# A change to a kernel

A Trainium2 kernel in raw Bass for eight cores. Each change is traced through the code before it is run; then its result is given, and at the end why.

## The inputs

The reference program's inputs, by name, type and shape, before any split over the cores:

~~~text
L0_attn_a_x: float32 [4, 2048, 256]
L0_attn_a_Wq: float32 [256, 256]
L0_attn_a_Wk: float32 [256, 256]
L0_attn_a_Wv: float32 [256, 256]
L0_attn_a_Wo: float32 [256, 256]
L0_attn_b_Wq: float32 [256, 256]
L0_attn_b_bq: float32 [256]
L0_attn_b_Wk: float32 [256, 256]
L0_attn_b_bk: float32 [256]
L0_attn_b_Wv: float32 [256, 256]
L0_attn_b_bv: float32 [256]
L0_ffn_W_r: float32 [256, 256]
L0_ffn_W_k: float32 [256, 256]
L0_ffn_W_v: float32 [256, 256]
L0_ffn_mu_r: float32 [256]
L0_ffn_mu_k: float32 [256]
~~~

## The kernel

This version passes the check below. Parts that the changes do not touch are left out, as marked.

~~~python
from collections import namedtuple
from contextlib import ExitStack
import concourse.bass as bass
from concourse import mybir
F32 = mybir.dt.float32
BF16 = mybir.dt.bfloat16
ALU = mybir.AluOpType
ACT = mybir.ActivationFunctionType
AX = mybir.AxisListType
P = 128
NCORES = 8
B, T, C = 4, 2048, 256
H, D = 16, 16
CH = C // P
BANK = 512
G = 4
HG = H // G
VW = 32
W = 64
# ... lines 20 to 22 left out
QW, SEG_TILES = 116, 5
QSEG = QW * SEG_TILES
L = 2 * QSEG
QT = 2 * SEG_TILES
QUARTER = T // 4
FAR_PART = T // 2 - QSEG
FAR_WIDTH, FAR_TILES = FAR_PART // 4, 4
FAR = 2 * FAR_PART
NK = FAR + L
# ... lines 32 to 50 stand in the diff
    return chunk.width * chunk.tiles
def wait_past(eng, semaphore, count):
    if count > 0:
        eng.wait_ge(semaphore, count)
def wait_last(eng, semaphores, n, each):
    for i, s in enumerate(semaphores):
        wait_past(eng, s, each * len(range(i, n, len(semaphores))))
def fill_values(eng, tiles):
# ... lines 59 to 74 stand in the diff
        return sum(it.on_vector for it in items[:n])
    seen, pairs = set(), []
    covered = set()
    for c, ch in enumerate(chunks):
# ... lines 79 to 84 left out
        return sum(len(p) for p in pairs_of[:c])
    def sb(name, shape, dt=F32):
        return memory.enter_context(nc.sbuf_tensor(f"{stage}_{name}", shape, dt))
    def sem(name):
        return ctx.enter_context(nc.semaphore(f"{stage}_{name}"))
    def psum(name, shape):
        return memory.enter_context(nc.psum_tensor(f"{stage}_{name}", shape, F32))
# ... lines 92 to 96 left out
        w_sb = [sb(f"w{n}_sb", [P, CH, C]) for n in "qkv"]
# ... lines 98 to 104 left out
    power = sb("power", [P, NJ])
    eps = sb("eps", [P, NJ])
# ... lines 107 to 115 stand in the diff
    if x_tiles is None:
        x_loaded = [sem(f"x_loaded{i}") for i in range(X_BUFFERS)]
    if not loaded:
        w_loaded = sem("w_loaded")
# ... lines 120 to 131 left out
    pool_rest_done = sem("pool_rest_done")
    dve_rest_done = sem("dve_rest_done")
    mid_done = sem("mid_done")
    pool_low_done = sem("pool_low_done")
    dve_low_done = sem("dve_low_done")
# ... lines 137 to 142 stand in the diff
            return xt[0:ch.width, c % X_BUFFERS, 0:ch.tiles]
        return x_tiles[0:ch.width, ch.start // QW:ch.start // QW + ch.tiles]
    def wait_stored(eng, chunks_stored, more=0):
        wait_last(eng, parts_stored, sum(it.chunk < chunks_stored for it in items) + more, 16)
    def sync(sp, loads_after):
        def load_x(c):
            ch = chunks[c]
            sp.dma_start(rows_of(c), x_rows[ch.start:ch.start + size(ch)].rearrange(
                "(j p) c -> p j c", p=ch.width)).then_inc(x_loaded[c % X_BUFFERS], 16)
# ... lines 152 to 159 stand in the diff
        for c, ch in enumerate(chunks):
            if x_tiles is None and c + X_BUFFERS < len(chunks):
                sp.wait_ge(xn_done, c + 1)
                load_x(c + X_BUFFERS)
            for i, it in enumerate(of_chunk[c], -len(of_chunk[c])):
                if it.on_vector:
                    sp.wait_ge(dve_low_done, on_dve(it.n) + 1)
                else:
                    sp.wait_ge(pool_low_done, on_pool(it.n) + 1)
                dst, at = (q_parts, ch.start - first_query) if it.which == 0 else (k_parts, ch.start)
                sp.dma_start(dst[:, it.half * P:(it.half + 1) * P, at:at + size(ch)].rearrange("s p t -> p s t"),
                             parts[:, it.n % slots, :, 0:size(ch)]).then_inc(parts_stored[it.n % slots], 16)
                if (c, i) in loads_after:
                    loads_after[c, i]()
    def norm(gp, c):
        ch = chunks[c]
        tiles = (slice(0, ch.width), c % 2, slice(0, ch.tiles))
# ... lines 177 to 182 left out
    def pool_first(gp, c):
# ... lines 184 to 191 stand in the diff
            gp.wait_ge(high_done, it.n + 1)
            gp.tensor_tensor(rest[:, it.n % 4, 0:cols], full[:, it.n % 4, 0:cols],
                             parts[:, it.n % slots, 0, 0:cols], ALU.subtract).then_inc(pool_rest_done, 1)
        def take_mid(it):
            cols = size(chunks[it.chunk])
            gp.wait_ge(mid_done, it.n + 1)
            gp.tensor_tensor(parts[:, it.n % slots, 2, 0:cols], rest[:, it.n % 4, 0:cols],
# ... lines 199 to 211 stand in the diff
            dve.wait_ge(x_loaded[c % X_BUFFERS], 16 * (c // X_BUFFERS + 1))
# ... lines 213 to 223 left out
        ch = chunks[c]
# ... lines 225 to 231 left out
    def vector_first(dve, c):
# ... lines 233 to 236 left out
        statistics(dve, c)
# ... lines 238 to 243 stand in the diff
                    if items[it.n - 4].on_vector:
                        dve.wait_ge(dve_low_done, on_dve(it.n - 3))
# ... lines 246 to 252 left out
            own = [it for it in of_chunk[c] if it.on_vector]
            for it in own:
                dve.wait_ge(high_done, it.n + 1)
                dve.tensor_tensor(rest[:, it.n % 4, 0:size(ch)], full[:, it.n % 4, 0:size(ch)],
                                  parts[:, it.n % slots, 0, 0:size(ch)], ALU.subtract).then_inc(dve_rest_done, 1)
            for r in pairs_of[c]:
                dve.wait_ge(v_ready, r + 1)
                for a, (slot, part, _, rows) in enumerate(pairs[r][1]):
                    at = slice(part, part + rows)
                    op = dve.tensor_tensor(v_sb[at, slot, :, 0:D], pV[at, r % 2, a].rearrange("p (h d) -> p h d", d=D),
                                           v_bias[at].rearrange("p (h d) -> p h d", d=D), ALU.add)
                op.then_inc(v_done, 1)
            if c + 2 < len(chunks):
                normal(dve, c + 2)
            for it in own:
                dve.wait_ge(mid_done, it.n + 1)
                dve.tensor_tensor(parts[:, it.n % slots, 2, 0:size(ch)], rest[:, it.n % 4, 0:size(ch)],
                                  parts[:, it.n % slots, 1, 0:size(ch)], ALU.subtract).then_inc(dve_low_done, 1)
    def scalar(act):
        def copy_T(c):
            ch = chunks[c]
            for h in range(CH):
# ... lines 275 to 277 left out
        def high(it):
            cols = size(chunks[it.chunk])
            act.wait_ge(full_done, it.n + 1)
            wait_past(act, parts_stored[it.n % slots], 16 * (it.n // slots))
            act.activation(parts[:, it.n % slots, 0, 0:cols], full[:, it.n % 4, 0:cols], ACT.Copy
                           ).then_inc(high_done, 1)
        def mid(it):
            cols = size(chunks[it.chunk])
            if it.on_vector:
                act.wait_ge(dve_rest_done, on_dve(it.n) + 1)
            else:
# ... lines 289 to 300 stand in the diff
                copy_T(c + 1)
            for it in its[1:]:
                mid(it)
    def tensor(pe):
# ... lines 305 to 314 left out
        if not loaded:
# ... lines 316 to 323 stand in the diff
                mm.then_inc(qk_ready, 1)
            if c + 1 < len(chunks):
                transpose(c + 1)
            for r in pairs_of[c]:
                wait_past(pe, v_done, r - 1)
                for a, (_, part, row, rows) in enumerate(pairs[r][1]):
                    for h in range(CH):
                        mm = pe.matmul(pV[part:part + rows, r % 2, a], xnT[:, h, row:row + rows], w_sb[2][:, h],
                                       start=(h == 0), stop=(h == CH - 1))
                mm.then_inc(v_ready, 1)
    def wait_psum_read(pe):
# ... lines 335 to 344 stand in the diff
KEY_TILES = [(i * FAR_WIDTH, FAR_WIDTH) for i in range(2 * FAR_TILES)] + [(FAR + i * QW, QW) for i in range(QT)]
FIRST_TILE = (2 * FAR_TILES, FAR_TILES, 0)
# ... lines 347 to 358 left out
UNITS = [u for n in range(len(TURNS)) for u in units_of(n)]
STARTS = [next(i for i, u in enumerate(UNITS) if u.turn == n) for n in range(len(TURNS))]
CHUNK_ENDS = [i for i, u in enumerate(UNITS) if u.last]
# ... lines 362 to 367 left out
        first = KEY_TILES[FIRST_TILE[s]][0]
        end = FAR_PART if s == EXTRA else FAR + (s * SEG_TILES + i + 1) * QW
        parts = -(-(end - first) // BANK)
# ... lines 371 to 377 left out
PIECES = [pieces_of(n) for n in range(len(TURNS))]
# ... lines 379 to 383 left out
    out, spent, done = [], 0, 0
    for u, cost in enumerate(unit_cost):
        rate = max([(needed[n] - spent) / sum(unit_cost[u:end + 1]) for n, end in due.items() if end >= u] + [0])
        target, first = spent + rate * cost, done
# ... lines 388 to 400 left out
    out, place = [], lead
    for at in range(steps):
# ... lines 403 to 409 left out
    flipped = bank[0:rows, 0:cols]
# ... lines 411 to 429 left out
def project_and_attend_full(nc, stage, consts, ident, identb, q_extra, k_extra, project_into, load_later, q_parts,
                            k_parts, v_sb, o_rows):
    with ExitStack() as ctx:
        def sb(name, shape, dt=F32):
            return ctx.enter_context(nc.sbuf_tensor(f"{stage}_{name}", shape, dt))
        def sem(name):
            return ctx.enter_context(nc.semaphore(f"{stage}_{name}"))
# ... lines 437 to 449 left out
        weights = sb("weights", [QW, len(LOCAL_TURNS), 2, ROWS])
# ... lines 451 to 454 left out
        flipped = sb("flipped", [ROWS, 2, QW])
# ... lines 456 to 462 left out
        q_local = sb("q_local", [FULL_ROWS, 2, H, QSEG], BF16)
        k_local = sb("k_local", [FULL_ROWS, H, NK - FAR_PART], BF16)
        pS = psum("pS", [P, 2, 2, BANK])
        pM = psum("pM", [P, RING_BANKS, BANK])
        pO = psum("pO", [P, BANK])
        ident_loaded = sem("ident_loaded")
# ... lines 469 to 475 stand in the diff
        maxes_set = sem("maxes_set")
        s_ready = sem("s_ready")
        p_ready = sem("p_ready")
        p_used = sem("p_used")
        ring_ready = sem("ring_ready")
        ring_read = sem("ring_read")
        negmax_done = sem("negmax_done")
        split_step = sem("split_step")
# ... lines 484 to 489 left out
        N_C, N_QK = 4, 7
# ... lines 491 to 507 stand in the diff
                            {STARTS[n] - MAX_STEPS + 1: [n] for n in range(1, len(TURNS))}, steps, lead)
# ... lines 509 to 515 left out
        def divided(i):
# ... lines 517 to 519 left out
            first = s * SEG_TILES + tile0
            out = o_rows[0:QW, first:first + tiles, g * HG * D:(g + 1) * HG * D].rearrange("p j (h d) -> p j h d", d=D)
# ... lines 522 to 532 stand in the diff
            eng.wait_ge(split_step, done + 2)
            eng.tensor_copy(max_parts[:, 1], max_rest[:, 0]).then_inc(split_step, 1)
            eng.wait_ge(split_step, done + 3)
            eng.tensor_tensor(max_rest[:, 1], max_rest[:, 0], max_parts[:, 1], ALU.subtract).then_inc(split_step, 1)
            eng.wait_ge(split_step, done + 4)
            eng.tensor_copy(max_parts[:, 2], max_rest[:, 1]).then_inc(split_step, 1)
# ... lines 539 to 579 stand in the diff
        @block.gpsimd
        def _(pool):
# ... lines 582 to 587 left out
            def merge(k, i, place):
# ... lines 589 to 601 left out
                pool.tensor_tensor(inv[:, 0:tiles], merged[:, 0:tiles, :, D:D + 1], power[:, 0:tiles], ALU.pow
# ... lines 603 to 624 stand in the diff
        def _(pe):
# ... lines 626 to 629 left out
            projection.wait_psum_read(pe)
# ... lines 631 to 644 stand in the diff
                                   start=False, stop=True)
                mm.then_inc(ring_ready, 1)
# ... lines 647 to 649 left out
            def turn_sums(bank, i):
                tiles = Q_CHUNKS[UNITS[CHUNK_ENDS[i]].chunk][1]
                pe.wait_ge(o_copied, i + 1)
# ... lines 653 to 659 stand in the diff
                if use.kind == "piece":
# ... lines 661 to 665 left out
                elif use.kind == "turn":
# ... lines 667 to 672 stand in the diff
                wait_past(pe, p_ready, 2 * (u - 1) + pair + 1)
                for a in range(2):
                    h = 2 * pair + a
                    mm = pe.matmul(pS[0:rows, pair, a, unit.lo:unit.width], keys(g * HG + h, key, rows),
                                   queries(s, g * HG + h, unit.start + unit.lo, unit.width - unit.lo),
                                   start=True, stop=not unit.diagonal)
                    if unit.diagonal:
                        mm = pe.matmul(pS[0:rows, pair, a, unit.lo:unit.lo + QW], identb[0:QW, 0:QW], mask_k[0:QW, 0:QW],
                                       start=False, stop=True)
                mm.then_inc(s_ready, 1)
# ... lines 683 to 698 left out
            for at, uses in enumerate(uses_at):
                pieces = [use for use in uses if use.kind == "piece"]
                if at < len(UNITS):
                    if at == 0:
                        for use in pieces[:EARLY]:
# ... lines 704 to 715 stand in the diff
                    values(at - 1)
# ... lines 717 to 743 left out
        def _(dve):
# ... lines 745 to 762 left out
            def weigh(bank, place, i):
# ... lines 764 to 774 left out
                if i == local_ends[-1]:
# ... lines 776 to 780 left out
                    dve.reciprocal(inv[:, 0:tiles], merged[:, 0:tiles, :, D:D + 1]).then_inc(last_step, 1)
                    dve.wait_ge(last_step, 2)
# ... lines 783 to 791 stand in the diff
                projection.vector_first(dve, c)
# ... lines 793 to 828 left out
        def sb(name, shape, dt=F32):
            return ctx.enter_context(nc.sbuf_tensor(f"{stage}_{name}", shape, dt))
        def sem(name):
            return ctx.enter_context(nc.semaphore(f"{stage}_{name}"))
# ... lines 833 to 852 left out
        pS = psum("pS", [P, 2, HG, 2 * P])
# ... lines 854 to 859 left out
        max_loaded = sem("max_loaded")
        s_ready = sem("s_ready")
        p_ready = sem("p_ready")
        o_ready = sem("o_ready")
        ring_ready = sem("ring_ready")
        ring_read = sem("ring_read")
        negmax_done = sem("negmax_done")
        split_step = sem("split_step")
        o_copied = sem("o_copied")
        inv_done = sem("inv_done")
        N_QK = 12
# ... lines 871 to 876 left out
        lead_pieces = sorted(BAND_PIECES, key=lambda p: p[1])
        first_late = next(i for i, (_, t) in enumerate(lead_pieces) if (t + 2) * P + W > LAST_CHUNK)
        lead = len(lead_pieces) + 1
# ... lines 880 to 921 left out
            def store_max(g):
                sp.wait_ge(split_step, 4 * g + 4)
                for s in range(3):
                    row = BAND_ROWS - 3 + s
                    sp.dma_start(q_op[row:row + 1, g * HG:(g + 1) * HG].rearrange("r h (t q) -> r (h t) q", q=P),
                                 max_parts[:, s]).then_inc(max_loaded, 16)
# ... lines 928 to 983 left out
            def scores(at, g, j):
                lo, hi = (P if j == 0 else 0), (P + LAST_Q if j == BT - 1 else 2 * P)
                edge = 0 if j == 0 else 2 if j == BT - 1 else 1
                wait_past(pe, p_ready, at - 1)
                for h in range(HG):
                    pe.matmul(pS[:, at % 2, h, lo:hi], identb[:], mask_k[:, edge, lo:hi], start=True, stop=False)
                    mm = pe.matmul(pS[:, at % 2, h, lo:hi], k_op[:, g * HG + h, j * P:(j + 1) * P],
                                   q_op[:, g * HG + h, (j - 1) * P + lo:(j - 1) * P + hi], start=False, stop=True)
                mm.then_inc(s_ready, 1)
# ... lines 993 to 1107 left out
def mix(nc, ctx, early, memory, stage, ident, x_tiles, o_rows, wo_sb, wr_sb, wk_sb, wv_sb, mu, out_rows, v_next):
    chunks = LOCAL_CHUNKS
    NC = len(chunks)
    def sb(name, shape, of=memory):
        return of.enter_context(nc.sbuf_tensor(f"{stage}_{name}", shape, F32))
    def sem(name):
        return ctx.enter_context(nc.semaphore(f"{stage}_{name}"))
# ... lines 1115 to 1129 left out
    xnT = sb("xnT", [P, CH, 1 + L])
# ... lines 1131 to 1165 left out
        first = chunks[c].start // QW
        return slice(first, first + chunks[c].tiles)
    pairs = [(c, n, ch.start // QW + 2 * n) for c, ch in enumerate(chunks) for n in range(ch.tiles // 2)]
    of_chunk = [[r for r, pair in enumerate(pairs) if pair[0] == c] for c in range(NC)]
    def pairs_before(c):
        return sum(len(rs) for rs in of_chunk[:c])
    def sync(sp):
        if out_rows is not None:
            for r, (c, n, tile) in enumerate(pairs):
                sp.wait_ge(x2_done, r + 1)
                sp.dma_start(out_rows[tile * QW:(tile + 2) * QW].rearrange("(j p) c -> p j c", p=QW),
                             x_tiles[0:QW, tile:tile + 2]).then_inc(x_stored, 16)
            sp.wait_ge(x_stored, 16 * len(pairs))
# ... lines 1179 to 1224 left out
        at = tiles_of(c)
# ... lines 1226 to 1236 left out
        at = tiles_of(c)
# ... lines 1238 to 1387 left out
    def wait_psum_read(pe):
        pe.wait_ge(xnT_done, 2 * NC)
        pe.wait_ge(gate_done, len(pairs))
        pe.wait_ge(prod_done, len(pairs))
    return Mix(sync, pool, residual, normal, vector, scalar, tensor, wait_rows, wait_psum_read)
# ... lines 1393 to 1399 stand in the diff
    with ExitStack() as ctx:
        def sb(name, shape, dt=F32, of=ctx):
            return of.enter_context(nc.sbuf_tensor(name, shape, dt))
# ... lines 1403 to 1410 stand in the diff
        wo_sb, wr_sb, wk_sb, wv_sb, *wb_sb = w_sb = [sb(f"{n}_sb", [P, CH, C]) for n in names]
# ... lines 1412 to 1414 left out
        mask_q = sb("mask_q", [P, 3, 2, 2 * P])
# ... lines 1416 to 1422 stand in the diff
            sp.dma_start(x_mid[:], x[FAR:NK].rearrange("(j p) c -> p j c", p=QW)).then_inc(loaded, 16)
# ... lines 1424 to 1437 left out
        def project_local(*memory):
            return project(*memory, "proj_b", ident, None, x_mid, [*wb_sb, qk_bias, v_bias], True, LOCAL_CHUNKS, 0, L, 4,
                           q_parts, k_parts, v_band, V_BAND)
        with ExitStack() as values:
            v_far = sb("v_far", [P, len(KEY_TILES), H, VW], F32, values)
            project_and_attend_full(nc, "full", consts, ident, identb, q_extra, k_extra, project_all, load_later,
                                    q_parts, k_parts, v_far, o_rows)
        v_band = sb("v_band", [P, BT, H, VW])
# ... lines 1446 to 1456 left out
    extra = 0 if inner else 1
    return np.concatenate([*far, *local, local[extra]]), extra
def constants(core):
# ... lines 1460 to 1462 left out
        parts = []
# ... lines 1464 to 1468 left out
    eye = np.eye(P, dtype=np.float32)
# ... lines 1470 to 1481 stand in the diff
    for i in range(3):
# ... lines 1483 to 1488 left out
        key = t * P - W + c
        return masked((c[None, :] >= p[:, None]) & (c[None, :] - p[:, None] <= P) & ((key >= 0) & (key < L))[None, :])
    def band_k(j):
        key = j * P - W + p
        valid = (c[None, :] >= p[:, None]) & (c[None, :] - p[:, None] <= P) & ((key >= 0) & (key < L))[:, None]
        return masked(valid)
    unmerged = np.zeros((QW, 2), np.float32)
# ... lines 1496 to 1501 stand in the diff
        "band_q": np.stack([np.stack([band_q(t), band_q(t + 1)], 1) for t in (0, 2, BT - 2)], 1).astype(np.float32),
# ... lines 1503 to 1513 left out
        return nc.dram_tensor(name, a.shape, _mybir.dt.from_np(a.dtype), kind="ExternalInput").ap()
# ... lines 1515 to 1525 left out
    consts = {n[6:]: given(n, a) for n, a in per_core[0].items() if n.startswith("const_")}
# ... lines 1527 to 1535 left out
~~~

## The check

Each version is built for the chip and then run in the instruction-level simulator with its race detector on. The run must end, and the outputs must be finite and agree with the reference within bounds. A version can fail by a data race, a semaphore race, a deadlock, NaN or inf, wrong values, a read of memory that it has not written, or a refusal by the build. The simulator fills memory that was never written with NaN and refuses most reads of bytes that still belong to an earlier tile.

## Change 1, to the kernel above

~~~diff
--- before.py
+++ after.py
@@ -32,19 +32,25 @@
 NT = NK + QSEG
 EXTRA = 2
 Chunk = namedtuple("Chunk", "start width tiles")
-Projection = namedtuple("Projection", "sync pool_first pool vector_first vector scalar tensor wait_stored wait_psum_read wait_done")
+Projection = namedtuple("Projection", "sync pool_first pool vector_first vector scalar tensor wait_stored wait_psum_read "
+                                      "wait_strips wait_computed wait_done")
 LOCAL_CHUNKS = [Chunk(0, QW, 2), Chunk(2 * QW, QW, 4), Chunk(6 * QW, QW, 4)]
-ALL_CHUNKS = [Chunk(NK, QW, 3), Chunk(NK + 3 * QW, QW, 2), Chunk(0, FAR_WIDTH, 4), Chunk(FAR_PART, FAR_WIDTH, 4),
+ALL_CHUNKS = [Chunk(NK, QW, 2), Chunk(NK + 2 * QW, QW, 3), Chunk(0, FAR_WIDTH, 4), Chunk(FAR_PART, FAR_WIDTH, 4),
               Chunk(FAR, QW, 3), Chunk(FAR + 3 * QW, QW, 2), Chunk(FAR + QSEG, QW, 3), Chunk(FAR + QSEG + 3 * QW, QW, 2)]
-EXTRA_CHUNKS = 3
+STRIP_CHUNKS = 3
+PART_SLOTS = 14
 Q_PART = [0, 0, 1, 1, 0, 2]
 K_PART = [0, 1, 0, 1, 2, 0]
 NPROD = len(Q_PART) * D
 Q_CHUNKS = [(0, 2), (2, 3)]
-STEPS = 3 * len(Q_CHUNKS)
+STEPS = 2 * len(Q_CHUNKS)
 NPOS = 3 * STEPS + 3
 FULL_ROWS = NPROD + NPOS + 3
 BAND_ROWS = NPROD + 3
+STRIP = P // HG
+STRIP_FIXED = D + len(Q_CHUNKS)
+STRIP_ROWS = STRIP_FIXED + 1
+Strips = namedtuple("Strips", "queries keys query_fixed key_fixed")
 def product_rows(s):
     return slice(s, NPROD, len(Q_PART))
 def size(chunk):
@@ -59,16 +65,23 @@
     eng.memset(tiles[:, :, :, D:D + 1], 1.0)
     return eng.memset(tiles[:, :, :, D + 1:VW], 0.0)
 def project(nc, ctx, memory, wait_rows, stage, ident, x_rows, x_tiles, weights, loaded, chunks, first_query, end_key, slots,
-            q_parts, k_parts, v_sb, v_tiles):
+            q_parts, k_parts, v_sb, v_tiles, kept_parts=None, strips=None):
     n_rows = max(ch.start + size(ch) for ch in chunks)
     Item = namedtuple("Item", "n chunk which half on_vector")
     items = []
+    Strip = namedtuple("Strip", "n chunk which group")
+    in_strips = []
     for c, ch in enumerate(chunks):
         which = [w for w, of in enumerate((ch.start >= first_query, ch.start < end_key)) if of]
+        if strips is not None and c < STRIP_CHUNKS:
+            in_strips += [Strip(len(in_strips) + g, c, which[0], g) for g in range(G)]
+            continue
         kinds = [(w, m) for m in range(CH) for w in which]
         for i, (which, m) in enumerate(kinds):
             items.append(Item(len(items), c, which, m, i == 3))
     of_chunk = [[it for it in items if it.chunk == c] for c in range(len(chunks))]
+    strips_of = [[st for st in in_strips if st.chunk == c] for c in range(len(chunks))]
+    query_strips = sum(st.which == 0 for st in in_strips)
     def on_pool(n):
         return sum(not it.on_vector for it in items[:n])
     def on_dve(n):
@@ -107,9 +120,14 @@
     rstd = sb("rstd", [P, 2, NJ])
     xn = sb("xn", [P, 2, NJ, C])
     xnT = sb("xnT", [P, CH, n_rows])
-    full = sb("full", [P, 4, BANK])
-    rest = sb("rest", [P, 4, BANK])
-    parts = sb("parts", [P, slots, 3, BANK], BF16)
+    columns = max(size(ch) for ch in chunks)
+    full = sb("full", [P, 4, columns])
+    rest = sb("rest", [P, 4, columns])
+    parts = sb("parts", [P, slots, 3, columns], BF16) if kept_parts is None else kept_parts
+    if strips is not None:
+        w_strips = sb("w_strips", [P, 2, CH, G, HG, STRIP])
+        query_fixed = sb("query_fixed", [P, len(Q_CHUNKS), G])
+        key_fixed = sb("key_fixed", [P, FAR_PART])
     pT = psum("pT", [P, CH, BANK])
     pQK = psum("pQK", [P, 4, BANK])
     pV = psum("pV", [P, 2, 2, C])
@@ -137,6 +155,18 @@
     v_ready = sem("v_ready")
     v_done = sem("v_done")
     parts_stored = [sem(f"parts_stored{i}") for i in range(slots)]
+    if strips is not None:
+        fixed_loaded = sem("fixed_loaded")
+        w_strips_zero = sem("w_strips_zero")
+        w_strips_set = sem("w_strips_set")
+        strip_ready = sem("strip_ready")
+        query_strip_done = sem("query_strip_done")
+        key_strip_done = sem("key_strip_done")
+    def wait_strip(eng, n):
+        if n < query_strips:
+            eng.wait_ge(query_strip_done, n + 1)
+        else:
+            eng.wait_ge(key_strip_done, n - query_strips + 1)
     def rows_of(c):
         ch = chunks[c]
         if x_tiles is None:
@@ -152,8 +182,11 @@
         if x_tiles is None:
             load_x(0)
         if not loaded:
-            for w, src in zip((w_sb[1], w_sb[0], w_sb[2]), (weights[1], weights[0], weights[2])):
+            for w, src in zip(w_sb, weights):
                 sp.dma_start(w[:], src.rearrange("(h p) d -> p h d", p=P)).then_inc(w_loaded, 16)
+        if strips is not None:
+            sp.dma_start(query_fixed[:], strips.query_fixed).then_inc(fixed_loaded, 16)
+            sp.dma_start(key_fixed[:], strips.key_fixed).then_inc(fixed_loaded, 16)
         if x_tiles is None:
             for c in range(1, X_BUFFERS):
                 load_x(c)
@@ -184,8 +217,17 @@
         if c == 0:
             gp.memset(eps[:], EPS)
             gp.memset(power[:], -0.5).then_inc(const_set, 1)
+            if strips is not None:
+                gp.memset(w_strips[:], 0.0).then_inc(w_strips_zero, 1)
             gp.wait_ge(const_set, 1)
         norm(gp, c)
+        if c == 0 and strips is not None:
+            gp.wait_ge(w_loaded, 16 * len(w_sb))
+            gp.wait_ge(w_strips_zero, 1)
+            for w in range(2):
+                for h in range(CH):
+                    gp.tensor_copy(w_strips[:, w, h, :, :, 0:D], w_sb[w][:, h].rearrange("p (g j d) -> p g j d", g=G, d=D)
+                                   ).then_inc(w_strips_set, 1)
     def pool(gp):
         def take_high(it):
             cols = size(chunks[it.chunk])
@@ -199,13 +241,15 @@
                              parts[:, it.n % slots, 1, 0:cols], ALU.subtract).then_inc(pool_low_done, 1)
         for c in range(len(chunks)):
             mine = [it for it in of_chunk[c] if not it.on_vector]
-            take_high(mine[0])
+            if mine:
+                take_high(mine[0])
             for i in range(1, len(mine)):
                 take_high(mine[i])
                 take_mid(mine[i - 1])
             if c + 2 < len(chunks):
                 norm(gp, c + 2)
-            take_mid(mine[-1])
+            if mine:
+                take_mid(mine[-1])
     def statistics(dve, c):
         ch = chunks[c]
         if x_tiles is None:
@@ -238,6 +282,12 @@
         normal(dve, c)
     def vector(dve):
         for c, ch in enumerate(chunks):
+            for st in strips_of[c]:
+                if st.which == 1:
+                    dve.wait_ge(fixed_loaded, 32)
+                    dve.wait_ge(strip_ready, st.n + 1)
+                    dve.tensor_tensor(strips.keys[:, st.group, ch.start:ch.start + size(ch)], pQK[:, st.n % 4, 0:size(ch)],
+                                      key_fixed[:, ch.start:ch.start + size(ch)], ALU.add).then_inc(key_strip_done, 1)
             for it in of_chunk[c]:
                 dve.wait_ge(qk_ready, it.n + 1)
                 if it.n >= 4:
@@ -289,12 +339,23 @@
                 act.wait_ge(pool_rest_done, on_pool(it.n) + 1)
             act.activation(parts[:, it.n % slots, 1, 0:cols], rest[:, it.n % 4, 0:cols], ACT.Copy
                            ).then_inc(mid_done, 1)
+        def query_strip(st):
+            ch = chunks[st.chunk]
+            first = ch.start - chunks[0].start
+            act.wait_ge(fixed_loaded, 32)
+            act.wait_ge(strip_ready, st.n + 1)
+            act.activation(strips.queries[:, st.group, first:first + size(ch)], pQK[:, st.n % 4, 0:size(ch)], ACT.Identity,
+                           bias=query_fixed[:, st.chunk, st.group:st.group + 1], scale=0.25).then_inc(query_strip_done, 1)
         copy_T(0)
         for c in range(len(chunks)):
+            for st in strips_of[c]:
+                if st.which == 0:
+                    query_strip(st)
             its = of_chunk[c]
-            high(its[0])
-            high(its[1])
-            mid(its[0])
+            if its:
+                high(its[0])
+                high(its[1])
+                mid(its[0])
             for it in its[2:]:
                 high(it)
             if c + 1 < len(chunks):
@@ -316,8 +377,20 @@
             pe.wait_ge(w_loaded, 16 * len(w_sb))
         for c, ch in enumerate(chunks):
             pe.wait_ge(xnT_done, 2 * c + 2)
+            for st in strips_of[c]:
+                if st.n == 0:
+                    pe.wait_ge(w_strips_set, 2 * CH)
+                if st.n >= 4:
+                    wait_strip(pe, st.n - 4)
+                for h in range(CH):
+                    mm = pe.matmul(pQK[:, st.n % 4, 0:size(ch)],
+                                   w_strips[:, st.which, h, st.group].rearrange("p j d -> p (j d)"),
+                                   xnT[:, h, ch.start:ch.start + size(ch)], start=(h == 0), stop=(h == CH - 1))
+                mm.then_inc(strip_ready, 1)
             for it in of_chunk[c]:
                 wait_past(pe, full_done, it.n - 3)
+                if it.n < 4 and in_strips:
+                    wait_strip(pe, len(in_strips) - 4 + it.n)
                 for h in range(CH):
                     mm = pe.matmul(pQK[:, it.n % 4, 0:size(ch)], w_sb[it.which][:, h, it.half * P:(it.half + 1) * P],
                                    xnT[:, h, ch.start:ch.start + size(ch)], start=(h == 0), stop=(h == CH - 1))
@@ -335,10 +408,18 @@
         pe.wait_ge(xnT_done, 2 * len(chunks))
         pe.wait_ge(full_done, len(items))
         pe.wait_ge(v_done, len(pairs))
+    def wait_strips(eng):
+        wait_strip(eng, query_strips - 1)
+        wait_strip(eng, len(in_strips) - 1)
+    def wait_computed(eng):
+        eng.wait_ge(pool_low_done, on_pool(len(items)))
+        eng.wait_ge(dve_low_done, on_dve(len(items)))
+        eng.wait_ge(v_done, len(pairs))
     def wait_done(eng):
         wait_stored(eng, len(chunks))
         eng.wait_ge(v_done, len(pairs))
-    return Projection(sync, pool_first, pool, vector_first, vector, scalar, tensor, wait_stored, wait_psum_read, wait_done)
+    return Projection(sync, pool_first, pool, vector_first, vector, scalar, tensor, wait_stored, wait_psum_read, wait_strips,
+                      wait_computed, wait_done)
 Turn = namedtuple("Turn", "segment group")
 TURNS = [Turn(s, g) for s in (EXTRA, 1, 0) for g in range(G)]
 LOCAL_TURNS = [n for n, turn in enumerate(TURNS) if turn.segment != EXTRA]
@@ -469,7 +550,6 @@
         c_loaded = sem("c_loaded")
         later_loaded = sem("later_loaded")
         filled = sem("filled")
-        extra_loaded = [sem(f"extra_loaded{i}") for i in range(2)]
         k_loaded = [sem(f"k_loaded{i}") for i in range(2)]
         q_loaded = [[sem(f"q_loaded{s}{i}") for i in range(2)] for s in range(2)]
         max_loaded = sem("max_loaded")
@@ -491,17 +571,22 @@
         SPLIT_STEPS = 5
         FILL_SPLIT = 9
         HEADS = [(0, HG), (HG, H)]
-        def queries(s, h, first, width, rows=FULL_ROWS):
-            seg = q_extra[0:rows, 0] if s == EXTRA else q_local[0:rows, s]
-            return seg[:, h, first:first + width]
-        def keys(h, first, width, rows=FULL_ROWS):
-            return (k_extra[0:rows, h, first:first + width] if first < FAR_PART else
-                    k_local[0:rows, h, first - FAR_PART:first - FAR_PART + width])
+        def strip(h, maxima):
+            first = h % HG * STRIP
+            return slice(first, first + (STRIP_ROWS if maxima else STRIP_FIXED))
+        def queries(s, h, first, width, maxima=True):
+            if s == EXTRA:
+                return q_extra[strip(h, maxima), h // HG, first:first + width]
+            return q_local[0:FULL_ROWS if maxima else FULL_ROWS - 3, s, h, first:first + width]
+        def keys(h, first, width, maxima=True):
+            if first < FAR_PART:
+                return k_extra[strip(h, maxima), h // HG, first:first + width]
+            return k_local[0:FULL_ROWS if maxima else FULL_ROWS - 3, h, first - FAR_PART:first - FAR_PART + width]
         pS_banks = [pS[:, i // 2, i % 2] for i in range(4)]
         def lead_bank(i):
             i = i % LEAD_BANKS
             return pM[:, i] if i < RING_BANKS else pS_banks[i - RING_BANKS]
-        lead_pieces = sorted(PIECES[0], key=lambda p: p.head)
+        lead_pieces = PIECES[0]
         lead = len(lead_pieces) + 1
         steps = len(UNITS) + 2
         uses_at = ring_uses(dict(enumerate(spread_pieces())), {end + 2: [i] for i, end in enumerate(CHUNK_ENDS)},
@@ -522,11 +607,14 @@
             return out, merged[:, 0:tiles, :, 0:D], inv[:, 0:tiles].to_broadcast([QW, tiles, HG, D])
         finish_at = {STARTS[n] - MAX_STEPS: n for n in range(1, len(TURNS))}
         def splits_on_pool(n):
-            return 1 <= n < 2 * G
+            return n < 2 * G
+        def maxima_loaded(n):
+            return 16 * min(n, G) + 48 * max(n - G, 0)
         def split_maxima(eng, n, place):
             eng.wait_ge(ring_read, place + 1)
-            wait_past(eng, max_loaded, 48 * n)
-            done = SPLIT_STEPS * n
+            if n > G:
+                eng.wait_ge(max_loaded, maxima_loaded(n))
+            done = SPLIT_STEPS * (n - G)
             eng.tensor_copy(max_parts[:, 0], flipped[:, n % 2]).then_inc(split_step, 1)
             eng.wait_ge(split_step, done + 1)
             eng.tensor_tensor(max_rest[:, 0], flipped[:, n % 2], max_parts[:, 0], ALU.subtract).then_inc(split_step, 1)
@@ -539,41 +627,40 @@
         block = ctx.enter_context(nc.Block())
         @block.sync
         def _(sp):
-            def load_keys(dst, first, end, heads, signal):
+            def fix_keys(heads, signal):
                 lo, hi = heads
-                sp.dma_start(dst[NPROD:FULL_ROWS, lo:hi], consts["k_fixed"][:, first:end].rearrange(
-                    "r (a t) -> r a t", a=1).to_broadcast([NPOS + 3, hi - lo, end - first])).then_inc(signal, 16)
+                sp.dma_start(k_local[NPROD:FULL_ROWS, lo:hi], consts["k_fixed"][:, FAR_PART:NK].rearrange(
+                    "r (a t) -> r a t", a=1).to_broadcast([NPOS + 3, hi - lo, NK - FAR_PART])).then_inc(signal, 16)
+            def load_keys(heads, signal):
+                lo, hi = heads
                 for s in range(6):
-                    sp.dma_start(dst[product_rows(s), lo:hi], k_parts[K_PART[s], lo * D:hi * D, first:end].rearrange(
+                    sp.dma_start(k_local[product_rows(s), lo:hi], k_parts[K_PART[s], lo * D:hi * D, FAR_PART:NK].rearrange(
                         "(h d) t -> d h t", d=D)).then_inc(signal, 16)
-            def load_queries(dst, s, heads, signal):
+            def fix_queries(s, heads, signal):
                 lo, hi = heads
-                cols = slice(s * QSEG, (s + 1) * QSEG)
-                sp.dma_start(dst[NPROD:NPROD + NPOS, lo:hi], consts["q_fixed"][lo:hi, :, cols].rearrange(
-                    "h r t -> r h t")).then_inc(signal, 16)
+                sp.dma_start(q_local[NPROD:NPROD + NPOS, s, lo:hi], consts["q_fixed"][lo:hi, :, s * QSEG:(s + 1) * QSEG
+                    ].rearrange("h r t -> r h t")).then_inc(signal, 16)
+            def load_queries(s, heads, signal):
+                lo, hi = heads
                 for part in range(6):
-                    sp.dma_start(dst[product_rows(part), lo:hi], q_parts[Q_PART[part], lo * D:hi * D, cols].rearrange(
-                        "(h d) t -> d h t", d=D)).then_inc(signal, 16)
-            def load_extra_queries(i):
-                projection.wait_stored(sp, EXTRA_CHUNKS)
-                load_queries(q_extra[:, 0], EXTRA, HEADS[i], extra_loaded[i])
-            def load_extra_keys(i):
-                load_keys(k_extra, 0, FAR_PART, HEADS[i], extra_loaded[i])
+                    sp.dma_start(q_local[product_rows(part), s, lo:hi], q_parts[Q_PART[part], lo * D:hi * D,
+                        s * QSEG:(s + 1) * QSEG].rearrange("(h d) t -> d h t", d=D)).then_inc(signal, 16)
             def load_masks():
                 for dst, name in ((identb, "identb"), (mask_q, "mask_q"), (mask_k, "mask_k"), (unmerged, "unmerged")):
                     sp.dma_start(dst[:], consts[name]).then_inc(c_loaded, 16)
             sp.dma_start(ident[:], consts["ident"]).then_inc(ident_loaded, 16)
-            projection.sync(sp, {(0, -1): load_masks,
-                                 (EXTRA_CHUNKS, -1): lambda: load_extra_queries(0),
-                                 (EXTRA_CHUNKS + 1, -1): lambda: load_extra_keys(0),
-                                 (EXTRA_CHUNKS + 2, -1): lambda: load_extra_queries(1),
-                                 (EXTRA_CHUNKS + 3, -1): lambda: load_extra_keys(1)})
+            projection.sync(sp, {(STRIP_CHUNKS, -1): load_masks})
+            projection.wait_computed(sp)
+            for i in range(2):
+                fix_keys(HEADS[i], k_loaded[i])
+                fix_queries(1, HEADS[i], q_loaded[1][i])
             projection.wait_done(sp)
             for i in range(2):
-                load_keys(k_local, FAR_PART, NK, HEADS[i], k_loaded[i])
-                load_queries(q_local[:, 1], 1, HEADS[i], q_loaded[1][i])
+                load_keys(HEADS[i], k_loaded[i])
+                load_queries(1, HEADS[i], q_loaded[1][i])
             for i in range(2):
-                load_queries(q_local[:, 0], 0, HEADS[i], q_loaded[0][i])
+                fix_queries(0, HEADS[i], q_loaded[0][i])
+                load_queries(0, HEADS[i], q_loaded[0][i])
             sp.wait_ge(p_used, STARTS[G])
             loads = load_later(sp, later_loaded)
             sp.wait_ge(later_loaded, 16 * loads)
@@ -603,22 +690,25 @@
                                    ).then_inc(merge_done, 1)
                 pool.wait_ge(merge_done, 4 * k + 3)
                 pool.tensor_tensor(*divided(i), ALU.mult).then_inc(merge_done, 1)
-            def store_max(n):
+            def store_max(n, place):
                 s, g = TURNS[n]
-                pool.wait_ge(split_step, SPLIT_STEPS * (n + 1))
+                if s == EXTRA:
+                    pool.wait_ge(ring_read, place + 1)
+                    pool.dma_start(q_extra[STRIP_FIXED::STRIP, g].rearrange("r (t q) -> r t q", q=QW), flipped[:, n % 2]
+                                   ).then_inc(max_loaded, 16)
+                    return
+                pool.wait_ge(split_step, SPLIT_STEPS * (n - G + 1))
                 for part in range(3):
                     row = FULL_ROWS - 3 + part
-                    at = slice(row, row + 1)
-                    seg = q_extra[at, 0] if s == EXTRA else q_local[at, s]
-                    pool.dma_start(seg[:, g * HG:(g + 1) * HG].rearrange("r h (t q) -> r (h t) q", q=QW),
+                    pool.dma_start(q_local[row:row + 1, s, g * HG:(g + 1) * HG].rearrange("r h (t q) -> r (h t) q", q=QW),
                                    max_parts[:, part]).then_inc(max_loaded, 16)
-            store_max(0)
+            store_max(0, lead - 1)
             for uses in uses_at:
                 for use in uses:
                     if use.kind == "flip":
-                        if splits_on_pool(use.what):
+                        if use.what >= G and splits_on_pool(use.what):
                             split_maxima(pool, use.what, use.place)
-                        store_max(use.what)
+                        store_max(use.what, use.place)
                     elif use.kind == "turn" and use.what in local_ends:
                         merge(local_ends.index(use.what), use.what, use.place)
         @block.tensor
@@ -631,14 +721,14 @@
             def wait_loaded(s, first_group):
                 i = 0 if first_group else 1
                 if s == EXTRA:
-                    pe.wait_ge(extra_loaded[i], 2 * 16 * N_QK)
+                    projection.wait_strips(pe)
                 else:
                     pe.wait_ge(k_loaded[i], 16 * N_QK)
                     pe.wait_ge(q_loaded[s][i], 16 * N_QK)
             def piece_into(bank, p):
                 s, g = TURNS[p.turn]
-                h, rows = g * HG + p.head, FULL_ROWS - 3
-                mm = pe.matmul(bank[0:QW, 0:p.width], queries(s, h, p.tile * QW, QW, rows), keys(h, p.key, p.width, rows),
+                h = g * HG + p.head
+                mm = pe.matmul(bank[0:QW, 0:p.width], queries(s, h, p.tile * QW, QW, False), keys(h, p.key, p.width, False),
                                start=True, stop=not p.diagonal)
                 if p.diagonal:
                     mm = pe.matmul(bank[0:QW, p.width - QW:p.width], identb[0:QW, 0:QW], mask_q[0:QW, 0:QW],
@@ -653,7 +743,7 @@
                 for j in range(tiles):
                     mm = pe.transpose(bank[0:QW, j * P:(j + 1) * P], o_sb[:, j * QW:(j + 1) * QW], ident[:])
                 mm.then_inc(ring_ready, 1)
-            waited = {(EXTRA, True)}
+            waited = {(EXTRA, True), (EXTRA, False)}
             def use_ring(use):
                 wait_past(pe, ring_read, max(lead, use.place - RING_BANKS + 1))
                 bank = pM[:, use.place % RING_BANKS]
@@ -667,6 +757,15 @@
                     turn_sums(bank, use.what)
                 else:
                     flip_maxima(bank, use.what)
+            def scores_in_strips(u):
+                unit = UNITS[u]
+                g, (key, rows) = TURNS[unit.turn].group, KEY_TILES[unit.tile]
+                wait_past(pe, p_ready, 2 * u)
+                for h in range(HG):
+                    mm = pe.matmul(pS[0:rows, h // 2, h % 2, 0:unit.width], keys(g * HG + h, key, rows),
+                                   queries(EXTRA, g * HG + h, unit.start, unit.width), start=True, stop=True)
+                    if h % 2 == 1:
+                        mm.then_inc(s_ready, 1)
             def scores(u, pair):
                 unit = UNITS[u]
                 (s, g), (key, rows) = TURNS[unit.turn], KEY_TILES[unit.tile]
@@ -704,12 +803,17 @@
                             use_ring(use)
                         uses, pieces = uses[EARLY:], pieces[EARLY:]
                     if at in STARTS:
-                        pe.wait_ge(max_loaded, 48 * (UNITS[at].turn + 1))
+                        pe.wait_ge(max_loaded, maxima_loaded(UNITS[at].turn + 1))
                     cuts = [round(len(pieces) * f) for f in CUTS]
-                    scores(at, 0)
+                    in_strips = TURNS[UNITS[at].turn].segment == EXTRA
+                    if in_strips:
+                        scores_in_strips(at)
+                    else:
+                        scores(at, 0)
                     for use in pieces[:cuts[0]]:
                         use_ring(use)
-                    scores(at, 1)
+                    if not in_strips:
+                        scores(at, 1)
                     for use in pieces[cuts[0]:cuts[1]]:
                         use_ring(use)
                 if 1 <= at <= len(UNITS):
@@ -783,9 +887,12 @@
                     dve.tensor_tensor(*divided(i), ALU.mult)
             def take_maxima(bank, n, place):
                 dve.wait_ge(ring_ready, place + 1)
-                wait_past(dve, split_step, SPLIT_STEPS * (n - 1))
+                if n > G + 1:
+                    dve.wait_ge(split_step, SPLIT_STEPS * (n - 1 - G))
+                elif n > 1:
+                    dve.wait_ge(max_loaded, maxima_loaded(n - 1))
                 dve.tensor_copy(flipped[:, n % 2], bank[0:ROWS, 0:QW]).then_inc(ring_read, 1)
-                if not splits_on_pool(n):
+                if n >= G and not splits_on_pool(n):
                     split_maxima(dve, n, place)
             fill_values(dve, v_sb[:, 0:FILL_SPLIT]).then_inc(filled, 1)
             for c in range(2):
@@ -1393,7 +1500,7 @@
 def build(nc, ins, consts, out):
     def scratch(name, shape, dt=F32):
         return nc.dram_tensor(name, shape, dt, kind="Internal").ap()
-    q_parts = scratch("q_parts", [3, C, L + QSEG], BF16)
+    q_parts = scratch("q_parts", [3, C, L], BF16)
     k_parts = scratch("k_parts", [3, C, NK], BF16)
     x = ins["L0_attn_a_x"]
     v_full = [(k, 0, start, rows) for k, (start, rows) in enumerate(KEY_TILES)]
@@ -1403,8 +1510,9 @@
         ident = sb("ident", [P, P])
         identb = sb("identb", [P, P], BF16)
         with ExitStack() as extra:
-            q_extra = sb("q_extra", [FULL_ROWS, 1, H, QSEG], BF16, extra)
-            k_extra = sb("k_extra", [FULL_ROWS, H, FAR_PART], BF16, extra)
+            q_extra = sb("q_extra", [P, G, QSEG], F32, extra)
+            k_extra = sb("k_extra", [P, G, FAR_PART], F32, extra)
+            parts = sb("proj_a_parts", [P, PART_SLOTS, 3, max(size(ch) for ch in ALL_CHUNKS)], BF16, extra)
         o_rows = sb("o_rows", [QW, QT, C])
         x_mid = sb("x_mid", [QW, QT, C])
         names = ("L0_attn_a_Wo", "L0_ffn_W_r", "L0_ffn_W_k", "L0_ffn_W_v", "L0_attn_b_Wq", "L0_attn_b_Wk", "L0_attn_b_Wv")
@@ -1416,7 +1524,8 @@
         mask_k = sb("mask_k", [P, 3, 2 * P], BF16)
         def project_all(*memory):
             return project(*memory, "proj_a", ident, x, None, [ins[f"L0_attn_a_W{n}"] for n in "qkv"], False,
-                           ALL_CHUNKS, FAR, NK, 8, q_parts, k_parts, v_far, v_full)
+                           ALL_CHUNKS, FAR, NK, PART_SLOTS, q_parts, k_parts, v_far, v_full, parts,
+                           Strips(q_extra, k_extra, consts["query_strips"], consts["key_strips"]))
         def load_later(sp, loaded):
             columns = [(mu[:, 0], "L0_ffn_mu_k"), (mu[:, 1], "L0_ffn_mu_r"), (qk_bias[:, 0], "L0_attn_b_bq"),
                        (qk_bias[:, 1], "L0_attn_b_bk")]
@@ -1470,12 +1579,20 @@
     slope = three_parts(np.array([2.0 ** (-8.0 * h / H) for h in range(1, H + 1)], np.float32))
     position, extra = tokens_of(core)
     q_position, k_position = position[FAR:], position[:NK]
-    q_fixed = np.zeros((H, NPOS, L + QSEG), bf16)
+    q_fixed = np.zeros((H, NPOS, L), bf16)
     k_fixed = np.ones((NPOS + 3, NK), bf16)
+    query_strips = np.zeros((HG, STRIP, len(Q_CHUNKS), G), np.float32)
+    key_strips = np.zeros((HG, STRIP, FAR_PART), np.float32)
+    key_strips[:, STRIP_FIXED] = 1.0
     for s in range(3):
         for c, (tile0, tiles) in enumerate(Q_CHUNKS):
             step, q0 = s * len(Q_CHUNKS) + c, (s * SEG_TILES + tile0) * QW
             origin = round((q_position[q0] + tiles * QW / 2) / P) * P
+            if s == EXTRA:
+                for h in range(H):
+                    query_strips[h % HG, D + c, c, h // HG] = np.float32(2.0 ** (-8.0 * (h + 1) / H))
+                key_strips[:, D + c] = k_position[:FAR_PART] - origin
+                continue
             for i in range(3):
                 q_fixed[:, 3 * step + i, q0:q0 + tiles * QW] = slope[i][:, None]
                 k_fixed[3 * step + i] = (k_position // P * P - origin).astype(bf16)
@@ -1496,6 +1613,7 @@
     unmerged[:, 1 - extra] = -NEG
     return {
         "unmerged": unmerged,
+        "query_strips": query_strips.reshape(P, len(Q_CHUNKS), G), "key_strips": key_strips.reshape(P, FAR_PART),
         "ident": eye, "identb": eye.astype(bf16),
         "mask_q": masked(p[None, :] <= p[:, None]), "mask_k": masked(p[None, :] >= p[:, None]),
         "q_fixed": q_fixed, "k_fixed": k_fixed,
~~~

### Trace

1. The hunks in order.
   - Constants: `PART_SLOTS = 14`, `STRIP_CHUNKS = 3`, `STEPS = 4`, strip sizes, and the first two chunks become 2 and 3 tiles.
   - `project`: `Strip` items, `kept_parts`, `w_strips`, `query_fixed`, `key_fixed`, and `full`/`rest`/`parts` now `columns` wide.
   - Six new semaphores, and loads of the fixed rows.
   - Pool: memset and fill of `w_strips`, with guards on `mine`.
   - DVE: key strips from `pQK`. ACT: query strips from `pQK`. PE: strip matmuls. Two new waits, `wait_strips` and `wait_computed`.
   - Attention: `queries`/`keys` on strips, lead pieces unsorted, maxima stored directly for EXTRA, fixed rows loaded before stored parts, and `scores_in_strips`.
   - `build`: `q_extra` [P,4,580] F32, `k_extra` [P,4,444] F32 and `proj_a_parts` [P,14,3,444] BF16 in the `extra` stack. Host constants follow.

2. Sizes. QSEG = 580, FAR_PART = 444, FAR = 888, NK = 2048. STRIP = 32, STRIP_FIXED = 18, STRIP_ROWS = 19. Chunks 0 and 1 (start 2048 and 2280) are query only, chunk 2 (start 0) is key only. Strips 0-7 are queries and 8-11 are keys, so `query_strips` = 8. Items: chunk 3 has 2, chunks 4-7 have 4 each, 18 in all (n = 0..17). `columns` = 444.

3. Do the `pQK` banks hand over correctly? Strip 4 waits for query strip 0; strip 8 waits `query_strip_done` 5; strip 11 waits for strip 7. Item 0 waits `wait_strip(8)`, i.e. `key_strip_done >= 1`, and item 3 waits 4. Each bank is read before it is overwritten. `size` 444 fits 512 columns. Closed by `if it.n < 4 and in_strips`.

4. `w_strips`: the memset increments `w_strips_zero`, the four copies wait for it and for the weights, and PE waits `w_strips_set` 4 = 2*CH. Columns 16-31 of each strip stay 0, so fixed rows become 0 plus the constant. `key_fixed` and `query_fixed` are loaded before `fixed_loaded >= 32`. Strips 0-7 write all 128 rows, so the maxima row holds 0 until it is replaced.

5. Could strip matmuls collide in PSUM? The Trainium skill's PSUM page says that different row tiles must not write one bank together. Heads 0-3 start at partitions 0, 32, 64, 96 and write `pS[0:rows, h // 2, h % 2]`, four separate banks. Pieces each take their own ring place or lead bank. `wait_past(pe, p_ready, 2 * u)` covers both pairs of the previous unit. `s_ready` rises at h = 1 and h = 3, two per unit as before.

6. Maxima. `q_extra[18::32, g]` gives rows 18, 50, 82, 114, shape [4,5,116], from `flipped` of 20 rows. `maxima_loaded` gives 16, 32, 48, 64 for turns 0-3 and 112 after turn 4. DVE reuses `flipped[:, n % 2]` after `maxima_loaded(n - 1)`, which covers n-2. For n = 4 that is 48, covering turn 2. For n = 5, `n > G + 1` is false, so it waits 64, covering turn 3. For n = 6 it waits 5 splits, covering turn 4. These close.

7. Early fixed loads. `wait_computed` asks for all low parts and all V pairs, so xnT, full and rest are no longer in use when `k_local` rows 96 and up are written. Stores from `parts` may still run, hence `parts` was moved outside `memory`. Counts on `k_loaded` stay 1 + 6 = 7 = N_QK. `load_masks` at (3, -1) is reached, since chunk 3 has i = -2, -1.

8. Where does `parts` lie? `with ExitStack() as extra:` closes before `o_rows` is allocated, and the handles are used afterwards. The later tensors therefore take the freed bytes. This rests on the freed addresses being reused from the bottom, as that closed stack implies. Relative to the stack's start:
   - `q_extra` 4*580*4 = 9280: 0-9280.
   - `k_extra` 4*444*4 = 7104: 9280-16384.
   - `parts` 14*3*444*2 = 37296: 16384-53680.
   The old stack held 18560 + 14208 = 32768 bytes.

9. What is laid over it? `o_rows` 10*256*4 = 10240; `x_mid` 10240; seven weights of 2*256*4 = 2048 give 14336, in total 34816. Three omitted lines follow; the names used elsewhere are `mu`, `qk_bias` (columns) and `v_bias` (256 floats), about 1056 bytes if those are all. `mask_q` is 3*2*256*4 = 6144, `mask_k` 1536. The sum is about 43550. The next allocation is `v_far`, 18*16*32*4 = 36864 bytes. The old 32768 ended inside the weights; the new 53680 ends about 10100 bytes inside `v_far`.

10. Are the overlaid outer tensors safe? `x_mid` is visibly written by `load_later`, after `sp.wait_ge(p_used, STARTS[G])`, hence after `wait_done` and the EXTRA turns. In the full stage `o_rows` is written only by local merges. Neither disturbs strips or parts. `v_far` is different: it is written during the projection.

11. Which slots meet `v_far`? A slot is 3*444*2 = 2664 bytes. Offset 43550 - 16384 = 27166 falls inside slot 10 (26640-29304), so slots 10-13 overlap. One `v_far` tile is 2048 bytes, so tiles 0-3 and most of tile 4 lie under them. Ten slots would end at 43024; fourteen do not fit below `v_far`.

12. Trips. Chunk 2 writes V tiles 0-3 and chunk 3 writes tiles 4-7, through `dve.tensor_tensor(v_sb[at, slot, :, 0:D], ...)`. Items 10-13 belong to chunk 6. ACT then writes `parts[:, 10..13, 0, 0:348]` and part 1, and Pool or DVE writes part 2. The bf16 words replace finished values and the 1.0 column that `fill_values` set. Nothing rewrites tiles 0-4 afterwards.

13. Is it a race? `high(10)` waits `full_done >= 11`, an increment on DVE work queued after the chunk 2 and 3 V writes. On the reader side `wait_psum_read` waits `full_done` 18, and item 17's copy waits for the low part of item 13. PE reads of `v_far` thus come after the overwrite. The two sets of accesses are ordered, so damaged values are the expected result. Bf16 pairs read as fp32 are normally finite.

14. Weighing. Strip handover, maxima and counts close. The fault is the overlap of parts slots 10-13 with `v_far` tiles 0-4, on every schedule, if the omitted lines hold only those small tensors. The EXTRA segment reads keys 0-443 from exactly those tiles, so its weighted sums and denominators would be wrong. The forecast is finite but wrong output, with a residual chance that the omitted lines allocate enough space to keep the regions apart.

Verdict before the run: it gives wrong values (chance of passing: 42 in 100).

### Result

The version read memory that it had not written, or went out of bounds.

~~~text
RuntimeError: Attempt to read data for sbuf tensor v_far (id: 25) accessed memory that's potentially conflicting with
  - proj_a_parts (line 1509, 
~~~

## Trying a fix

Step 11 found it: proj_a_parts lies over v_far; the message is cut after line 1509. PART_SLOTS = 14 set it off. Likely mask_q and mask_k, loaded at chunk 3, lie under slots 7 to 10 too. Six slots end at 32368, below the weights' end, 34816.

~~~diff
--- before.py
+++ after.py
@@ -39,5 +39,5 @@
               Chunk(FAR, QW, 3), Chunk(FAR + 3 * QW, QW, 2), Chunk(FAR + QSEG, QW, 3), Chunk(FAR + QSEG + 3 * QW, QW, 2)]
 STRIP_CHUNKS = 3
-PART_SLOTS = 14
+PART_SLOTS = 6
 Q_PART = [0, 0, 1, 1, 0, 2]
 K_PART = [0, 1, 0, 1, 2, 0]
~~~

Both the allocation and the slot count follow PART_SLOTS, so parts covers only x_mid and weights, which are filled after wait_done, and misses the masks and v_far. The new risk is a circular wait: item n needs item n - 6 stored, always from an earlier chunk or the chunk's own past, as with four slots in proj_b. A fault in the strips or maxima hidden behind this one is the larger doubt. Chance of passing: 73 in 100.

The patched version passed the check.

The pass confirms the overlap with `v_far` and shows no circular wait at six slots; the patched version was not run on a chip. The patch cures the fault. It gives up part of the change: six slots, against 14 and the earlier 8, make computing, and so `wait_computed`, wait sooner on stores. "Likely mask_q and mask_k, loaded at chunk 3" guessed wrongly: the outer `mask_q` has four dimensions, the `mask_q[0:QW, 0:QW]` loaded there two. Nine slots end at 40360, also below `v_far`. That the seven weights are filled only after `wait_done`, as the try says, rests on left-out lines; the printed part of `load_later` shows the load of `x_mid` alone.

## Why change 1 failed

The deciding rule is the stated check, which refuses most reads of bytes that belong to another tile. A closed stack frees its bytes while the handles stay usable, so only what is laid over them, and when it is written, keeps them safe. Before the change the stack's 32768 bytes ended inside the weights, which were filled later. On a chip the overwrite is of real bytes, so `v_far` would hold bf16 parts (not run).

The trace in hindsight. The forecast was wrong in its letter, not in its place. Steps 8 to 12 found the overlap, and their figures recount correctly.

Step 13 went wrong: "so damaged values are the expected result". It showed that the accesses are ordered, which excludes a race, and then assumed that an ordered read of another tensor's bytes returns them. The check refuses such a read, so the run stops before any output is compared. Wrong values describe the chip, not this check.

Step 14 carried that error into the ranking. It also left the odds near even, although hidden tensors would have needed 53680 - 42496 = 11184 bytes to separate the regions, while `mu`, `qk_bias` and `v_bias` were put at about 1056. Its claim that the EXTRA segment reads keys 0-443 "from exactly those tiles" is slightly off: `FIRST_TILE` and `FAR_PART` give that segment tiles 0 to 3, and tile 4, which starts at key 444, belongs to segment 1. The trace named no second fault, and the run of the patched version showed none.

To carry over. When a buffer is added to a stack that closes while its handles stay in use, sum the tensors allocated over it up to the first one that is live with it. If the two overlap, most reads through one tensor of shared bytes that still belong to the other are refused by this check, even where the accesses are ordered.
